# A change to a kernel

A Trainium2 kernel in raw Bass. Each change is traced through the code before it is run; then its result is given, and at the end why.

## The inputs

From the reference program:

~~~python
kernel_name = 'mk_hybrid_d1_jaxref_r8_9dc3aa'
~~~

The reference program's inputs, by name, type and shape:

~~~text
L0_attn_a_x: float32 [4, 512, 128]
L0_attn_a_W_q: float32 [64, 128]
L0_attn_a_W_k: float32 [64, 128]
L0_attn_a_W_v: float32 [1024, 128]
L0_attn_a_W_nudge: float32 [16, 4, 4]
L0_attn_a_chamber_bonus: float32 [16, 16]
L0_attn_a_W_out: float32 [128, 1024]
L0_attn_a_simple_roots: float32 [4, 4]
L0_attn_b_Wq: float32 [128, 128]
L0_attn_b_Wk: float32 [128, 128]
L0_attn_b_Wv: float32 [128, 128]
L0_attn_b_Wo: float32 [128, 128]
L0_attn_b_gn_w: float32 [128]
L0_attn_b_gn_b: float32 [128]
L0_ffn_router_DE: float32 [128, 8]
L0_ffn_w_in_shared_FD: float32 [256, 128]
L0_ffn_w_out_shared_DF: float32 [128, 256]
L0_ffn_w_swiglu_FD: float32 [256, 128]
L0_ffn_w_in_eDF: float32 [8, 128, 256]
L0_ffn_w_swiglu_eDF: float32 [8, 128, 256]
L0_ffn_w_out_eFD: float32 [8, 256, 128]
~~~

## The kernel

This version passes the check below. Parts that the changes do not touch are left out, as marked.

~~~python
import numpy as np
import concourse.bass as bass
from concourse import mybir
from contextlib import ExitStack
def hybrid_block_kernel(nc: bass.Bass, x_in: bass.AP, w_qk: bass.AP, w_qk_rows: bass.AP, fold: bass.AP,
                        w_v: bass.AP, bonus: bass.AP, w_out: bass.AP, ret_qkv: bass.AP, ret_o: bass.AP,
                        gn: bass.AP, router: bass.AP, ffn_in: bass.AP, ffn_out: bass.AP,
                        consts: bass.AP, out: bass.AP):
    F32 = mybir.dt.float32
    BF16 = mybir.dt.bfloat16
    I32 = mybir.dt.int32
    ALU = mybir.AluOpType
    ACT = mybir.ActivationFunctionType
    AX = mybir.AxisListType
    P = 128
    B, T, D = x_in.shape
    TT = T // P
    NT = B * TT
    H = 16
# ... lines 20 to 23 left out
    J = TT * H
    DK = 4
# ... lines 26 to 28 left out
    E = router.shape[1]
    U = E + 1
    FF = ffn_in.shape[1] // (2 * U)
    EPS = 1e-5
# ... lines 33 to 38 left out
    NS = -(-((2 * NT * P + E * (P - 1)) // P) // NB) * NB
# ... lines 40 to 42 left out
    with ctx:
        def sb(name, shape, dt=F32):
            return ctx.enter_context(nc.sbuf_tensor(name, shape, dt))
        def sem(name):
            return ctx.enter_context(nc.semaphore(name))
        x = sb("x", [P, NT, D])
        cst = sb("cst", [P, consts.shape[1]])
        ident = cst[:, 0:128]
        causal = cst[:, 128:256]
        groupavg = cst[:, 256:384]
        statemask = cst[:, 384:512]
        qkdecay = cst[:, 512:768]
        order = cst[:, 768:776]
        decay128 = cst[:, 832:833]
        keyheads = cst[:, 833:837]
        tileno = cst[:, 837:837 + NS]
        queryheads = cst[:, 837 + NS:841 + NS]
# ... lines 60 to 64 left out
        rqkv = sb("rqkv", [P, 3 * D])
        rwo = sb("rwo", [P, D])
        gnw = sb("gnw", [P, 2])
        wproj = sb("wproj", [P, 4 * H * DK])
        wrows = sb("wrows", [H * DK, 2 * D])
        wfold = sb("wfold", [H * DK, 2 * H * DK])
        wv = sb("wv", [P, H * DV])
        wo = sb("wo", [P, 2 * NG, D])
        slots = sb("slots", [P, 2 * NT], I32)
        expert = sb("expert", [P, NS], I32)
        ints = sb("ints", [P, E], I32)
        ones = sb("ones", [P, P])
        zrow = sb("zrow", [P, D + 2])
        homes = sb("homes", [P, 2 * NT + NS], I32)
        home = sb("home", [P, NB], I32)
# ... lines 80 to 82 left out
        nv = sb("nv", [P, 3 * J])
        ny = sb("ny", [P, 3 * J])
        nt = sb("nt", [P, 3 * J])
        xn = sb("xn", [P, TT, D])
        xnT = sb("xnT", [P, T])
# ... lines 88 to 93 left out
        qt = sb("qt", [P, T], BF16)
        kt = sb("kt", [P, T], BF16)
        o = sb("o", [P, TT, HG * DV])
        ot = sb("ot", [P, 2, T])
# ... lines 98 to 114 left out
        bT = take(T)
        mT = take(T)
# ... lines 117 to 123 left out
        btab = sb("btab", [P, H, 16])
        blo = sb("blo", [P, J, 8])
        bdf = sb("bdf", [P, J, 8])
        qpart = sb("qpart", [P, 3, J * DK], BF16)
        kpart = sb("kpart", [P, 3, J * DK], BF16)
        mpart = sb("mpart", [P, 3, J], BF16)
        bpart = sb("bpart", [P, 3, J], BF16)
        bank = [ctx.enter_context(nc.psum_tensor(f"bank{i}", [P, 512], F32)) for i in range(8)]
        names = """
            x_loaded x_rest loads loads_v loads_late consts_ready zero_set zeroed finished stored phase seen
            fold_ready proj_ready xn_ready xn_turned xnT_ready qk_done qk_out qk_used v_done v_out
            dots_ready tanh_ready sig_used bonus_ready bonus_turned max_ready max_turned max_used
            k_cleared k_parts k_placed
# ... lines 137 to 144 stand in the diff
        fetched = [sem(f"fetched{b}") for b in range(B)]
        block = ctx.enter_context(nc.Block())
        def projected(eng):
            eng.drain().then_inc(S["phase"], 1)
            eng.wait_ge(S["phase"], 4)
        QB, KB, AVB, SB = bank[6], bank[7], bank[4:6], bank[0:4]
        BLK = [0, 512, 1024, 896]
        CHUNKS = [((0, 0),), ((1, 0), (3, 384)), ((2, 0),)]
        WIDTH = [512, 512, 256]
        TINY = 1e-38
        ve = nc.vector
        def rsqrt(v, y, t):
            ve.tensor_scalar(y.bitcast(I32), v.bitcast(I32), 1, None, ALU.logical_shift_right)
            ve.drain()
            ve.tensor_scalar(y.bitcast(I32), y.bitcast(I32), -1.0, float(0x5f3759df), ALU.mult, ALU.add)
            ve.drain()
            for _ in range(3):
                ve.tensor_tensor(t, y, y, ALU.mult)
                ve.drain()
                ve.scalar_tensor_tensor(t, t, -0.5, v, ALU.mult, ALU.mult)
                ve.drain()
                ve.scalar_tensor_tensor(y, t, 1.5, y, ALU.add, ALU.mult)
                ve.drain()
        def layernorm_stats(tiles):
# ... lines 169 to 175 left out
            inverse_deviations(slice(tiles[0], tiles[-1] + 1))
        def inverse_deviations(own):
            ve.tensor_scalar(nv[:, own], mv[:, own, 1], EPS, None, ALU.add)
            ve.drain()
            rsqrt(nv[:, own], lninv[:, own], nt[:, own])
        def normalise(b, outs, at=None):
            for t in range(TT):
                j = bass.ds(b * TT + t, 1)
                k = j if at is None else bass.ds(at + t, 1)
                last = ve.tensor_scalar(outs(t), x[:, j, :].rearrange("p a d -> p (a d)"),
                                        mv[:, k, 0:1].rearrange("p a d -> p (a d)"), lninv[:, k],
                                        ALU.subtract, ALU.mult)
            return last
        def normalise_early(b, part, rows):
            if part == 0:
                for t in range(TT):
                    ve.bn_stats(st6[:, t, :], x[:, bass.ds(b * TT + t, 1), :].rearrange("p a d -> p (a d)"))
                ve.drain()
                for t in range(TT):
                    ve.bn_aggr(mv[:, t, :], st6[:, t, :])
                ve.drain()
            elif part == 1:
                inverse_deviations(slice(0, TT))
                ve.drain()
            elif part == 2:
                normalise(b, lambda t: rows[:, 0, bass.ds(b * TT + t, 1), 0:D].rearrange("p a d -> p (a d)"),
                          at=0).then_inc(S["x_static"], 1)
        late_room = qks[:, :, :].rearrange("p s n -> p (s n)").bitcast(F32)
        rows_of = [v.rearrange("p (k t w) -> p k t w", k=2, t=NT)
                   for v in (big[:, 0:2 * NT * RW], late_room[:, STEPS * TT * P - 2 * NT * RW:STEPS * TT * P])]
        assert NT * RW <= NG * TT * HG * VW
        def proj_pe(pe):
            te = nc.tensor
            def project(b):
                pe.wait_ge(S["xn_ready"], b + 1)
                pe.sem_inc(S["seen"], 1)
                for t in range(TT):
                    last = te.transpose(bank[0][:, t * P:(t + 1) * P], xn[:, t, :], ident)
# ... lines 214 to 216 left out
                for t in range(TT):
                    last = te.matmul(bank[1 + t // 2][:, (t % 2) * 256:(t % 2) * 256 + 256],
                                     xnT[:, t * P:(t + 1) * P], wproj[:, :], start=True, stop=True)
# ... lines 220 to 222 left out
                for n in range(2 * TT):
                    pe.wait_ge(S["v_out"], b * 2 * TT + n + 1)
                    te.matmul(bank[3 + n % 2][:, :], xnT[:, (n // 2) * P:(n // 2 + 1) * P],
                              wv[:, (n % 2) * 512:(n % 2 + 1) * 512], start=True, stop=True)\
                        .then_inc(S["v_done"], 1)
            def turn_max(b):
                pe.wait_ge(S["max_ready"], b + 1)
                pe.wait_ge(S["max_used"], b + 1)
                pe.sem_inc(S["seen"], 1)
                for t in range(TT):
                    last = te.transpose(bank[6][:, t * H:(t + 1) * H], mT[0:H, t * P:(t + 1) * P],
                                        ident[0:H, 0:H])
                last.then_inc(S["max_turned"], 1)
            def turn_bonus(b):
                pe.wait_ge(S["bonus_ready"], b + 1)
                pe.sem_inc(S["seen"], 1)
                for t in range(TT):
                    last = te.transpose(bank[5][0:H, t * P:(t + 1) * P],
                                        bont[:, t * H:(t + 1) * H], ident)
# ... lines 242 to 244 left out
            te.matmul(bank[0][:, 0:64], wrows[:, 0:D], wfold[:, 0:64], start=True, stop=True)
            te.matmul(bank[0][:, 64:128], wrows[:, D:2 * D], wfold[:, 64:128], start=True, stop=True)\
                .then_inc(S["fold_ready"], 1)
            pe.wait_ge(S["proj_ready"], 1)
            pe.sem_inc(S["xn_turned"], 1)
# ... lines 250 to 259 left out
        def proj_act(act):
            se = nc.scalar
            act.wait_ge(S["fold_ready"], 1)
            se.activation(wproj[:, 128:256], bank[0][:, 0:128], ACT.Copy).then_inc(S["proj_ready"], 1)
            act.sem_inc(S["qk_out"], 1)
            act.sem_inc(S["v_out"], 2)
# ... lines 266 to 270 left out
            def copy_x(b):
                act.wait_ge(S["xn_turned"], b + 2)
                se.activation(xnT[:, :], bank[0][:, :], ACT.Copy).then_inc(S["xnT_ready"], 1)
            def copies(b):
                act.wait_ge(S["qk_done"], b + 1)
                act.wait_ge(S["qk_used"], b + 1)
                for half in range(2):
                    src = bank[1 + half][:, :].rearrange("p (t k g c) -> p t (k g) c", t=2, k=4, g=NG)
                    dst = qk.rearrange("p k (g t r) d -> p t (k g) (r d)", g=NG, t=TT)
                    dsq = sq.rearrange("p (k g t c) -> p t (k g) c", k=3, g=NG, t=TT)
                    for t in range(2):
                        se.activation(dsq[:, 2 * half + t], src[:, t, 0:3 * NG], ACT.Square)
                        last = se.activation(dst[:, 2 * half + t], src[:, t], ACT.Copy)
                last.then_inc(S["qk_out"], 1)
            def values(b, half):
                for n in range(half * TT, (half + 1) * TT):
                    act.wait_ge(S["v_done"], b * 2 * TT + n + 1)
                    for g in range(2):
                        last = se.activation(V[:, b, 2 * (n % 2) + g, n // 2, :, 0:DV],
                                             bank[3 + n % 2][:, g * 256:(g + 1) * 256]
                                             .rearrange("p (r w) -> p r w", r=HG), ACT.Copy)
                    last.then_inc(S["v_out"], 1)
            act.sem_inc(S["sig_used"], 1)
            act.wait_ge(S["k_cleared"], 1)
            def batch(b, final=False):
                copies(b)
                values(b, 0)
                values(b, 1)
                if not final:
                    copy_x(b + 1)
                tanh(b)
                act.wait_ge(S["k_parts"], b + 1)
                for slots_, i in (((0, 12, 20), 0), ((4, 16), 1), ((8,), 2)):
                    d = ks[:, bass.ds(b * NG, NG), :].rearrange("p g (q s) -> p (g q) s", s=SLOT)
                    for c in slots_:
                        last = se.activation(d[:, :, c:c + DK],
                                             kpart[:, i, :].rearrange("p (j w) -> p j w", w=DK), ACT.Copy)
                last.then_inc(S["k_placed"], 1)
# ... lines 309 to 329 left out
        def proj_pool(pool):
            ge = nc.gpsimd
# ... lines 332 to 339 left out
            ge.tensor_copy(homes[:, :], rowno).then_inc(S["zero_set"], 1)
# ... lines 341 to 348 left out
            with pool.Fori(0, B) as b:
                pool.wait_ge(S["tanh_ready"], b + 1)
                pool.sem_inc(S["seen"], 1)
# ... lines 352 to 366 left out
                pool.sem_inc(S["sig_used"], 1)
                pool.wait_ge(S["bonus_turned"], b + 1)
                pool.sem_inc(S["seen"], 1)
# ... lines 370 to 375 left out
        def proj_dve(dve):
            ve.memset(qs.rearrange("p s n -> p (s n)"), 0.0)
            dve.wait_ge(S["x_loaded"], 2 * 16)
            ve.tensor_copy(identb[:, :], ident).then_inc(S["consts_ready"], 1)
            layernorm_stats(range(TT))
            dve.sem_inc(S["qk_used"], 1)
            dve.sem_inc(S["k_placed"], 1)
            dve.sem_inc(S["max_used"], 1)
            dve.sem_inc(S["bonus_turned"], 1)
            def scale(b):
                dve.wait_ge(S["xn_turned"], b + 1)
                dve.sem_inc(S["seen"], 1)
                normalise(b, lambda t: xn[:, t, :]).then_inc(S["xn_ready"], 1)
# ... lines 389 to 392 left out
            def main(b, first=False):
# ... lines 394 to 403 left out
                ve.tensor_tensor(by4(dots), qk[:, 3], wide(rk), ALU.mult).then_inc(S["dots_ready"], 1)
# ... lines 405 to 411 left out
                dve.sem_inc(S["seen"], 1)
                split(ve, kv, kpart, res)
                dve.sem_inc(S["k_parts"], 1)
# ... lines 415 to 419 left out
            def scan(b):
                dve.wait_ge(S["bonus_turned"], b + 2)
                dve.sem_inc(S["seen"], 1)
# ... lines 423 to 427 left out
            def place_max(b):
                dve.wait_ge(S["max_turned"], b + 1)
                ve.tensor_scalar(mneg.rearrange("p (g t r) -> p t g r", g=NG, t=TT),
                                 bank[6][:, 0:J].rearrange("p (t g r) -> p t g r", t=TT, g=NG),
                                 -1.0, None, ALU.mult).then_inc(S["max_used"], 1)
# ... lines 433 to 459 left out
        def turn(te, s, to, src):
# ... lines 461 to 463 left out
            last.then_inc(S["turned"], 1)
# ... lines 465 to 472 left out
        def average(pe, te, s, g, tiles=range(TT)):
# ... lines 474 to 530 left out
        def attn_act(act):
            se = nc.scalar
            act.sem_inc(S["expd"], 4)
# ... lines 534 to 551 left out
        def attn_pool(pool):
            ge = nc.gpsimd
            def mask(s, g):
                for c, at, n in ((0, BLK[0], 1), (1, BLK[1], 2), (2, BLK[2], 1)):
                    pool.wait_ge(S["expd"], 12 * s + 3 * g + c + 5)
                    pool.sem_inc(S["seen"], 1)
# ... lines 558 to 560 left out
                    last = ge.affine_select(out=blk, in_=blk, compare_op=ALU.is_ge, fill=0.0, base=0,
                                            pattern=[[0, n], [1, P]] if n > 1 else [[1, P]],
                                            channel_multiplier=-1)
# ... lines 564 to 567 left out
        def attn_dve(dve):
            dve.sem_inc(S["normed"], 2)
            dve.sem_inc(S["added"], 1)
            def norm(s, g, first=False):
# ... lines 572 to 577 left out
                ve.tensor_tensor(o[:, :, g * DV:(g + 1) * DV], sums[:, :, 0:DV],
                                 rec[:, :].rearrange("p (t w) -> p t w", w=1).to_broadcast([P, TT, DV]),
                                 ALU.mult).then_inc(S["normed"], 1)
                ve.drain()
            def add(s):
# ... lines 583 to 587 left out
            def operands(s, c):
                dve.wait_ge(S["turned"], 2 * s + c + 1)
# ... lines 590 to 621 left out
        def room2(n):
            late[0] += n
            assert late[0] <= STEPS * TT * HG * VW
            return big[:, late[0] - n:late[0]]
# ... lines 626 to 651 left out
        def route_dve(dve, f):
# ... lines 653 to 676 left out
            ve.tensor_tensor(pick[2][:, :, :], pick[0][:, :, :], pick[1][:, :, :], ALU.add).then_inc(S["picked"], 1)
# ... lines 678 to 731 left out
        def route_pe(pe, f):
# ... lines 733 to 751 left out
            te.matmul(bank[4][:, 0:NT * E], causal, either, start=True, stop=True).then_inc(S["counted"], 1)
        def route_act(act, f):
            se = nc.scalar
            rows = rows_of[f]
            for b in range(B):
# ... lines 757 to 759 left out
                se.activation(xT2[b % 2], bank[b % 2][:, :], ACT.Copy).then_inc(S["x_copied"], 1)
# ... lines 761 to 763 left out
            se.activation(gts[:, :, :], top[:, :, :], ACT.Tanh, scale=0.5).then_inc(S["gated"], 1)
        def scatter_pool(pool, f):
            pool.wait_ge(S["routed"], f + 1)
            pool.wait_ge(S["zeroed"], 4 * 16)
            for t in range(NT):
                for k in range(2):
                    c = k * NT + t
                    nc.gpsimd.indirect_dma_start(xg[f][:, :], bass.IndirectOffsetOnAxis(slots[:, c:c + 1], 0),
                                                 rows_of[f][:, k, t, :], None).then_inc(S["scattered"], 16)
        def results_pool(pool, f):
            base = f * (NT + NS) + NT
            with pool.Fori(0, NS // NB) as i:
                for k in range(NB):
                    pool.wait_ge(S["y_copied"], base + i * NB + k + 2)
                    pool.wait_ge(S["homed"], f * NS + i * NB + k + 1)
                    pool.sem_inc(S["seen"], 1)
                    nc.gpsimd.indirect_dma_start(yg[f][:, :], bass.IndirectOffsetOnAxis(home[:, k:k + 1], 0),
                                                 ys[:, k, :], None).then_inc(stored_y[k], 16)
        def fetch_dve(dve, f, b):
            dve.wait_ge(fetched[b], 16 * 2 * (f + 1))
            for k in range(2):
                last = ve.tensor_tensor(x[:, b * TT:(b + 1) * TT, :], x[:, b * TT:(b + 1) * TT, :],
                                        back[:, b * TT:(b + 1) * TT, k, :], ALU.add)
                if k == 0:
                    ve.drain()
            return last
# ... lines 790 to 802 left out
        def units_sp(sp, f):
            for base, turns, shared in units_of(f):
# ... lines 805 to 808 left out
                with sp.Fori(0, turns) as i:
                    for k in range(NB):
                        j = i * NB + k
                        sp.wait_ge(S["u_copied"], base + j + 1)
# ... lines 813 to 822 left out
        def units_pe(pe, f):
# ... lines 824 to 826 left out
            for base, turns, shared in units_of(f):
# ... lines 828 to 834 left out
                def turn_x(i, k):
                    pe.wait_ge(loaded[k], 16 * (base // NB + i + 1))
                    pe.wait_ge(S["u_copied"], base + i * NB + k + NB - 1)
                    te.transpose(XTB[k % 2][:, 0:P], xs[:, k, 0:D], ident).then_inc(S["u_turned"], 1)
                def mid(i, k, w):
                    pe.wait_ge(S["u_copied"], base + i * NB + k + 1 + NB)
                    pe.wait_ge(S["hidden"], base + i * NB + k + 1)
                    te.matmul(MID[k][:, :], xT[:, k, :], wff[:, w, :], start=True, stop=True)\
                        .then_inc(S["mids"], 1)
                def turn_h(i, k):
                    pe.wait_ge(S["hidden"], base + i * NB + k + 1 + NB)
                    pe.wait_ge(S["h_copied"], base + i * NB + k + 1)
                    for c in range(2):
                        last = te.transpose(HTB[:, c * P:(c + 1) * P], hid[:, k, c * P:(c + 1) * P], ident)
                    last.then_inc(S["h_turned"], 1)
                def down(i, k, w):
                    pe.wait_ge(S["h_copied"], base + i * NB + k + 2)
                    pe.wait_ge(S["y_copied"], base + i * NB + k + 1)
# ... lines 853 to 856 left out
                def slot(i, k, first, final):
                    if k < NB - 1:
                        turn_x(i, k + 1)
                    elif not final:
                        turn_x(i + 1, 0)
                    mid(i, k, whose[k])
                    if not first or k >= 2:
                        turn_h(*ago(i, k, 2))
                    if not first or k >= 3:
# ... lines 866 to 868 left out
                    elif not final:
# ... lines 870 to 879 left out
        def units_act(act, f):
            se = nc.scalar
            if f == 0:
                act.sem_inc(S["h_copied"], 1)
            for base, turns, shared in units_of(f):
                def copy_h(i, k):
                    act.wait_ge(S["h_turned"], base + i * NB + k + 1)
                    se.activation(hT[:, k, :], HTB[:, 0:FF], ACT.Copy).then_inc(S["h_copied"], 1)
                def slot(i, k, first, final):
                    act.wait_ge(S["mids"], base + i * NB + k + 1)
                    se.activation(tan[:, k, :], MID[k][:, 0:FF], ACT.Tanh, scale=0.5 if shared else gate[:, k, 0:1])\
                        .then_inc(S["tanhs"], 1)
                    if not first or k >= 2:
                        copy_h(*ago(i, k, 2))
                    if not shared and (not first or k >= 3):
                        result(*ago(i, k, 3))
                def result(i, k):
                    if not (f == 0 and isinstance(i, int) and i == 0):
                        act.wait_ge(stored_y[k], 16 * (f * NS // NB + i))
                    act.wait_ge(S["downs"], base + i * NB + k + 1)
                    se.activation(ys[:, k, :], OUTB[:, 0:D], ACT.Copy).then_inc(S["y_copied"], 1)
# ... lines 901 to 908 left out
        def units_dve(dve, f):
            if f == 0:
                dve.sem_inc(S["hidden"], NB)
                dve.sem_inc(S["y_copied"], 1)
                dve.sem_inc(S["u_copied"], NB)
            for base, turns, shared in units_of(f):
                def copy_x(i, k):
                    dve.wait_ge(S["u_turned"], base + i * NB + k + 1)
                    ve.tensor_copy(gate[:, k, 0:2], xs[:, k, D:D + 2])
                    if not shared:
                        ve.tensor_copy(gate[:, k, 2:3].bitcast(I32), xs[:, k, D + 2:RW].bitcast(I32))
                    ve.tensor_copy(xT[:, k, :], XTB[k % 2][:, 0:P]).then_inc(S["u_copied"], 1)
                def hide(i, k):
                    dve.wait_ge(S["tanhs"], base + i * NB + k + 1)
                    ve.scalar_tensor_tensor(tan[:, k, :], tan[:, k, :], 1.0, MID[k][:, 0:FF], ALU.add, ALU.mult)
                    ve.drain()
                    ve.scalar_tensor_tensor(hid[:, k, :], tan[:, k, :], 0.5 if shared else gate[:, k, 1:2],
                                            MID[k][:, FF:2 * FF], ALU.mult, ALU.mult).then_inc(S["hidden"], 1)
                def result(i, k):
                    dve.wait_ge(S["downs"], base + i * NB + k + 1)
                    xj = x[:, i * NB + k, :]
                    ve.tensor_tensor(xj, xj, OUTB[:, 0:D], ALU.add).then_inc(S["y_copied"], 1)
                def keep_home(i, k):
                    if not (f == 0 and isinstance(i, int) and i == 0):
                        dve.wait_ge(stored_y[k], 16 * (f * NS // NB + i))
                    ve.tensor_copy(home[:, k:k + 1], gate[:, k, 2:3].bitcast(I32)).then_inc(S["homed"], 1)
                def slot(i, k, first, final):
                    if k < NB - 1:
                        copy_x(i, k + 1)
                    elif not final:
                        copy_x(i + 1, 0)
                    if not shared and (not first or k >= 2):
                        keep_home(*ago(i, k, 2))
                    if not first or k >= 1:
                        hide(*ago(i, k, 1))
                    if shared and (not first or k >= 3):
                        result(*ago(i, k, 3))
                copy_x(0, 0)
                unit_loop(dve, turns, slot)
                hide(turns - 1, NB - 1)
                if not shared:
                    keep_home(turns - 1, NB - 2)
                    keep_home(turns - 1, NB - 1)
                for k in range(NB - 3, NB):
                    if shared:
# ... lines 954 to 998 stand in the diff
                ve.tensor_tensor(state, STB[:, 0:D], statemask, ALU.mult).then_inc(S["r_state"], 1)
# ... lines 1000 to 1005 stand in the diff
        def r_norm_dve(dve, b, n, part):
            if part == 0:
                dve.wait_ge(S["r_ycopied"], b + 1)
                ve.bn_stats(st6[:, NT, :], y)
                ve.drain()
                ve.bn_aggr(st[:, 8:10], st6[:, NT, :]).then_inc(S["r_stats"], 1)
                ve.drain()
            elif part == 1:
                dve.wait_ge(S["r_avg"], 2 * b + 1)
                ve.tensor_copy(st[:, 2:4], YB[n][:, 0:2])
                ve.drain()
                ve.tensor_tensor(dev, st[:, 8:9], mu, ALU.subtract)
                ve.drain()
                ve.tensor_tensor(dev, dev, dev, ALU.mult).then_inc(S["r_stats"], 1)
                ve.drain()
            elif part == 2:
# ... lines 1022 to 1031 stand in the diff
                ve.tensor_scalar(zT, y, aa, bb, ALU.mult, ALU.add).then_inc(S["r_z"], 1)
        def r_add_dve(dve, b, n):
            dve.wait_ge(S["r_out"], b + 1)
            xb = x[:, bass.ds(b * TT, TT), :]
            ve.tensor_tensor(xb, xb, YB[n][:, :].rearrange("p (t d) -> p t d", t=TT), ALU.add)\
                .then_inc(S["r_added"], 1)
        assert B == 4
        def retain_loop(eng, batch):
            batch(0, 0, True, False)
            with eng.Fori(0, (B - 2) // RS) as i:
                for n in (1, 0):
# ... lines 1043 to 1087 stand in the diff
                if part_ != 1:
                    normalise_early(B - 2, (0, None, 1, 2)[part_], rows_of[1])
            r_add_dve(dve, B - 1, (B - 1) % RS)
# ... lines 1091 to 1156 stand in the diff
            te.matmul(YB[n][:, at], groupavg, src, start=True, stop=True).then_inc(S["r_avg"], 1)
        def r_out_pe(pe, te, b, n):
            pe.wait_ge(S["r_z"], b + 1)
            for t in range(TT):
                last = te.matmul(YB[n][:, t * P:(t + 1) * P], zT[:, t * P:(t + 1) * P], rwo[:, :],
                                 start=True, stop=True)
            last.then_inc(S["r_out"], 1)
        def retain_pe(pe):
            te = nc.tensor
            def batch(b, n, first, final):
                o_ = 1 - n
# ... lines 1168 to 1240 stand in the diff
            x_src = x_in.rearrange("b (t p) d -> p b t d", p=P)
            for dst, src in ((x[:, 0:TT, :], x_src[:, 0]), (cst[:], consts)):
                sp.dma_start(dst, src).then_inc(S["x_loaded"], 16)
            early = ((wproj[:, 0:2 * H * DK], w_qk), (wrows[:], w_qk_rows), (wfold[:], fold),
                     (btab[:], bonus.partition_broadcast(P)), (wv[:], w_v))
            for dst, src in early[0:3]:
                sp.dma_start(dst, src).then_inc(S["loads"], 16)
            for b in range(1, B):
                sp.dma_start(x[:, b * TT:(b + 1) * TT, :], x_src[:, b]).then_inc(S["x_rest"], 16)
            for dst, src in early[3:]:
                sp.dma_start(dst, src).then_inc(S["loads_v"], 16)
            late = ((wo[:], w_out), (wr[:], router), (wff[:], ffn_in), (wfo[:], ffn_out),
                    (rqkv[:], ret_qkv), (rwo[:], ret_o), (gnw[:], gn))
# ... lines 1254 to 1256 left out
            for f in range(2):
# ... lines 1258 to 1261 left out
                with nc.allow_non_contiguous_dma(reason="a word of each slot's row"):
                    sp.dma_start(slot_rows[:, :, D + 2:RW].bitcast(I32),
# ... lines 1264 to 1273 left out
        def _(pe):
# ... lines 1275 to 1283 left out
        def _(act):
# ... lines 1285 to 1293 left out
        def _(pool):
# ... lines 1295 to 1303 left out
        def _(dve):
# ... lines 1305 to 1312 left out
            for b in range(B):
                fetch_dve(dve, 1, b).then_inc(S["finished"], 1)
def host_layout(i):
    H, DK, D, P, E = 16, 4, 128, 128, 8
    NT = i["L0_attn_a_x"].size // D // P
    NS = -(-((2 * NT * P + E * (P - 1)) // P) // 4) * 4
# ... lines 1319 to 1322 left out
    a["w_qk"] = np.concatenate([wq.T, wk.T], 1)
    a["w_qk_rows"] = np.concatenate([wq, wk], 1)
    fold = np.zeros((H * DK, 2 * H * DK), np.float32)
    for h in range(H):
        s = slice(h * DK, (h + 1) * DK)
        fold[s, s] = f("L0_attn_a_W_nudge")[h]
        fold[s, slice(H * DK + h * DK, H * DK + (h + 1) * DK)] = f("L0_attn_a_simple_roots").T
    a["fold"] = fold
    a["w_v"] = f("L0_attn_a_W_v").T
    a["bonus"] = f("L0_attn_a_chamber_bonus")
    a["w_out"] = f("L0_attn_a_W_out").T.reshape(8, P, D).transpose(1, 0, 2)
    a["ret_qkv"] = np.concatenate([f(f"L0_attn_b_W{n}").T for n in "qkv"], 1)
    a["ret_o"] = f("L0_attn_b_Wo").T
# ... lines 1336 to 1338 left out
    pairs.append(np.concatenate([f("L0_ffn_w_in_shared_FD").T, f("L0_ffn_w_swiglu_FD").T], 1))
    a["ffn_in"] = np.concatenate(pairs, 1)
    outs = [f("L0_ffn_w_out_eFD")[e] for e in range(E)] + [f("L0_ffn_w_out_shared_DF").T]
    a["ffn_out"] = np.concatenate([w.reshape(2, P, D).transpose(1, 0, 2).reshape(P, 2 * D) for w in outs], 1)
    gam = 1.0 - 2.0 ** (-5.0 - np.arange(H) * (8.0 / H))
    ch = np.repeat(gam, D // H)
    tok = np.arange(P)[:, None]
# ... lines 1346 to 1367 left out
~~~

## The check

Each version is built for the chip and then run in the instruction-level simulator with its race detector on. The run must end, and the outputs must be finite and agree with the reference within bounds. A version can fail by a data race, a semaphore race, a deadlock, NaN or inf, wrong values, a read of memory that it has not written, or a refusal by the build. The simulator fills memory that was never written with NaN and refuses most reads of bytes that still belong to an earlier tile. The race detector takes semaphore waits and drains, with what follows from them, as order. Queue order serves between TensorE's matmuls and transposes, except in the row-tile case below; on another engine it does not order a compute instruction's write after an earlier compute instruction's read, whatever the distance. It also counts as data races, when nothing orders them, two engines on one PSUM bank and 32-partition quadrant, reads included; two matmuls from different row tiles of one tiling mode into one bank and quadrant; and two Pool instructions in which different Q7 cores both read or both write the same 16 partitions, the cores being counted from each operand's start partition. A wait on an engine's compute instruction covers its earlier compute instructions. Most reads of SBUF or PSUM bytes last written under another tensor's name are refused, padding included.

## Change 1, to the kernel above

~~~diff
--- before.py
+++ after.py
@@ -137,8 +137,8 @@
             turned operands scored expd masked averaged normed o_turned o_copied outed added
             x_static x_turned x_copied x_kept f_scored picked counted gated mapped routed scattered
             u_turned u_copied mids tanhs hidden h_turned h_copied downs y_copied homed
-            r_zeroed r_xn r_turned r_xT r_qk r_v r_vspread r_decayed r_opT r_op r_opq r_scored r_masked
-            r_kv r_state r_summed r_ycopied r_stats r_avg r_var r_affine r_z r_out r_added"""
+            r_zeroed r_xn r_turned r_tables r_xT r_proj r_vspread r_decayed r_op r_scored r_masked r_copied r_selected
+            r_kv r_state r_applied r_summed r_ycopied r_stats r_avg r_var r_affine r_z r_out r_added"""
         S = {n: sem(n) for n in names.split()}
         loaded = [sem(f"loaded{k}") for k in range(4)]
         stored_y = [sem(f"stored_y{k}") for k in range(4)]
@@ -954,45 +954,40 @@
                         result(turns - 1, k)
         late[0] = 0
         RS = 2
-        qk_d = room2(RS * TT * 2 * D).rearrange("p (n t c) -> p n t c", n=RS, t=TT)
+        k_d = room2(RS * T).rearrange("p (n t c) -> p n t c", n=RS, t=TT)
+        v_tok = room2(RS * T).rearrange("p (n t c) -> p n t c", n=RS, t=TT)
         qT = room2(RS * T).rearrange("p (n c) -> p n c", n=RS)
-        qR = room2(RS * 4 * T).rearrange("p (n t r c) -> p n t r c", n=RS, t=TT, r=4)
-        kT = room2(RS * 4 * T).rearrange("p (n m c) -> p n m c", n=RS, m=4)
-        sT = room2(2 * H * P).rearrange("p (n m r q) -> p n m r q", n=2, m=4, r=4)
+        kT = room2(RS * T).rearrange("p (n c) -> p n c", n=RS)
+        qm = room2(RS * 4 * T).rearrange("p (n t m c) -> p n t m c", n=RS, t=TT, m=4)
+        sT = room2(2 * H * P).rearrange("p (n r m q) -> p n r m q", n=2, r=4, m=4)
         state = room2(D)
         stmp = room2(D)
+        decT = room2(2 * P).rearrange("p (k c) -> p k c", k=2)
+        half = room2(1)
         vm = room[:, 0:RS * TT * 4 * D].rearrange("p (n t m c) -> p n t m c", n=RS, t=TT, m=4)
         y = room[:, RS * TT * 4 * D:RS * TT * 4 * D + T]
         zT = room[:, RS * TT * 4 * D + T:RS * TT * 4 * D + 2 * T]
         st = sb("st", [P, 16])
-        SCB, YB, STB, QKB, VB = (bank[1], bank[2]), (bank[0], bank[7]), bank[5], (bank[4], bank[6]), bank[3]
-        def newton(e, v, y_, t):
-            e.tensor_scalar(y_.bitcast(I32), y_.bitcast(I32), -1.0, float(0x5f3759df), ALU.mult, ALU.add)
-            e.drain()
-            for _ in range(3):
-                e.tensor_tensor(t, y_, y_, ALU.mult)
-                e.drain()
-                e.tensor_tensor(t, t, v, ALU.mult)
-                e.drain()
-                e.tensor_scalar(t, t, -0.5, 1.5, ALU.mult, ALU.add)
-                e.drain()
-                e.tensor_tensor(y_, t, y_, ALU.mult)
-                e.drain()
+        SCB, YB, STB, PRB = (bank[1], bank[2], bank[5], bank[6]), (bank[0], bank[7]), bank[4], bank[3]
+        BY_DVE, BY_ACT = (0, 1), (2, 3)
         mu, avar, dev, msq, aa, bb = (st[:, i:i + 1] for i in range(2, 8))
         def r_scale_dve(dve, b):
             normalise(b, lambda t: xn[:, t, :]).then_inc(S["r_xn"], 1)
-        def r_decay_dve(dve, b, n, c):
-            dve.wait_ge(S["r_qk"], 2 * b + c + 1)
-            ve.tensor_tensor(qk_d[:, n, 2 * c:2 * c + 2, :],
-                             QKB[c][:, :].rearrange("p (t c) -> p t c", t=2),
-                             qkdecay.rearrange("p (t c) -> p t c", t=1).to_broadcast([P, 2, 2 * D]),
+        def r_decay_dve(dve, b, n, part):
+            dve.wait_ge(S["r_proj"], 4 * b + part + 1)
+            to, table = ((qT[:, n, :].rearrange("p (t c) -> p t c", t=TT), decT[:, 0, :]),
+                         (kT[:, n, :].rearrange("p (t c) -> p t c", t=TT), decT[:, 1, :]),
+                         (k_d[:, n, :, :], qkdecay[:, D:2 * D]))[part]
+            ve.tensor_tensor(to, PRB[:, :].rearrange("p (t c) -> p t c", t=TT),
+                             table.rearrange("p (t c) -> p t c", t=1).to_broadcast([P, TT, D]),
                              ALU.mult).then_inc(S["r_decayed"], 1)
-        def r_mask_dve(dve, b, t, m):
-            dve.wait_ge(S["r_scored"], (b * TT + t) * 4 + m + 1)
-            ve.tensor_tensor(sT[:, t % 2, m, :, :],
-                             SCB[m % 2][:, :].rearrange("p (h q) -> p h q", h=4),
-                             causal.rearrange("p (h q) -> p h q", h=1).to_broadcast([P, 4, P]),
-                             ALU.mult).then_inc(S["r_masked"], 1)
+        def r_mask_dve(dve, b, t):
+            dve.wait_ge(S["r_scored"], b * TT + t + 1)
+            for r in BY_DVE:
+                ve.tensor_tensor(sT[:, t % 2, r, :, :],
+                                 SCB[r][:, :].rearrange("p (h q) -> p h q", h=4),
+                                 causal.rearrange("p (h q) -> p h q", h=1).to_broadcast([P, 4, P]),
+                                 ALU.mult).then_inc(S["r_masked"], 1)
         def r_state_dve(dve, b, t):
             dve.wait_ge(S["r_kv"], b * (TT - 1) + t + 1)
             if t == 0:
@@ -1000,6 +995,7 @@
             else:
                 ve.tensor_tensor(stmp, STB[:, 0:D], statemask, ALU.mult)
                 ve.drain()
+                dve.wait_ge(S["r_applied"], b * (TT - 1) + t)
                 ve.scalar_tensor_tensor(state, state, decay128, stmp, ALU.mult, ALU.add)\
                     .then_inc(S["r_state"], 1)
             ve.drain()
@@ -1022,10 +1018,8 @@
                 dve.wait_ge(S["r_avg"], 2 * b + 2)
                 ve.tensor_copy(msq, YB[n][:, 2:3])
                 ve.drain()
-                ve.scalar_tensor_tensor(nv[:, TT:TT + 1], msq, EPS, avar, ALU.add, ALU.add)
-                ve.drain()
-                ve.tensor_scalar(ny[:, TT:TT + 1].bitcast(I32), nv[:, TT:TT + 1].bitcast(I32), 1, None,
-                                 ALU.logical_shift_right).then_inc(S["r_var"], 1)
+                ve.scalar_tensor_tensor(nv[:, TT:TT + 1], msq, EPS, avar, ALU.add, ALU.add)\
+                    .then_inc(S["r_var"], 1)
                 ve.drain()
             else:
                 dve.wait_ge(S["r_affine"], b + 1)
@@ -1043,45 +1037,46 @@
                     batch(i * RS + 2 - n, n, False, False)
             batch(B - 1, 1, False, True)
         def retain_dve(dve):
-            dve.sem_inc(S["r_masked"], 2)
             def batch(b, n, first, final):
                 o_ = 1 - n
                 for t in range(TT):
-                    for r in range(4):
-                        if t < TT - 1:
-                            r_mask_dve(dve, b, t + 1, r)
-                        elif not final:
-                            r_mask_dve(dve, b + 1, 0, r)
-                        if r == 0 and t > 0:
-                            r_state_dve(dve, b, t - 1)
-                        if not final:
-                            if (t, r) == (0, 0):
-                                r_scale_dve(dve, b + 1)
-                            if (t, r) in ((1, 1), (1, 3)):
-                                r_decay_dve(dve, b + 1, o_, r // 2)
-                        if not first:
-                            if (t, r) in ((0, 1), (1, 0), (2, 0), (3, 0)):
-                                r_norm_dve(dve, b - 1, o_, t)
-                            if (t, r) == (3, 2):
-                                r_add_dve(dve, b - 1, o_)
-                        if n == 0 and not first or final:
-                            if (t, r) in ((0, 3), (1, 2), (2, 2)):
-                                normalise_early(b - 2, t, rows_of[1])
+                    if t > 0:
+                        r_state_dve(dve, b, t - 1)
+                    if t < TT - 1:
+                        r_mask_dve(dve, b, t + 1)
+                    elif not final:
+                        r_mask_dve(dve, b + 1, 0)
+                    if not final:
+                        if t == 0:
+                            r_scale_dve(dve, b + 1)
+                        elif t == 1:
+                            r_decay_dve(dve, b + 1, o_, 0)
+                            r_decay_dve(dve, b + 1, o_, 1)
+                        elif t == 2:
+                            r_decay_dve(dve, b + 1, o_, 2)
+                    if not first:
+                        r_norm_dve(dve, b - 1, o_, t)
+                        if t == TT - 1:
+                            r_add_dve(dve, b - 1, o_)
+                    if (n == 0 and not first or final) and t < TT - 1:
+                        normalise_early(b - 2, t, rows_of[1])
                 ve.drain()
             fetch_dve(dve, 0, 0)
             ve.drain()
             layernorm_stats(range(TT))
             ve.drain()
             r_scale_dve(dve, 0)
-            for b in range(1, B):
+            fetch_dve(dve, 0, 1)
+            for part in range(3):
+                if part == 0:
+                    dve.wait_ge(S["r_tables"], 1)
+                r_decay_dve(dve, 0, 0, part)
+            for b in range(2, B):
                 fetch_dve(dve, 0, b)
-            for c in range(2):
-                r_decay_dve(dve, 0, 0, c)
+            r_mask_dve(dve, 0, 0)
             ve.drain()
             layernorm_stats(range(TT, NT))
             ve.drain()
-            for r in range(4):
-                r_mask_dve(dve, 0, 0, r)
             retain_loop(dve, batch)
             for part_ in range(4):
                 r_norm_dve(dve, B - 1, (B - 1) % RS, part_)
@@ -1091,66 +1086,89 @@
             ve.drain()
         def retain_pool(pool):
             ge = nc.gpsimd
+            def select(b, t):
+                for i, r in enumerate(BY_ACT):
+                    pool.wait_ge(S["r_copied"], (b * TT + t) * len(BY_ACT) + i + 1)
+                    pool.sem_inc(S["seen"], 1)
+                    ge.affine_select(out=sT[:, t % 2, r, :, :], in_=sT[:, t % 2, r, :, :], compare_op=ALU.is_ge,
+                                     fill=0.0, base=0, pattern=[[0, 4], [1, P]], channel_multiplier=-1)\
+                        .then_inc(S["r_selected"], 1)
             def affine(b):
                 pool.wait_ge(S["r_var"], b + 1)
                 pool.sem_inc(S["seen"], 1)
-                newton(ge, nv[:, TT:TT + 1], ny[:, TT:TT + 1], nt[:, TT:TT + 1])
+                ge.tensor_tensor(ny[:, TT:TT + 1], nv[:, TT:TT + 1], half, ALU.pow)
+                pool.drain()
                 ge.tensor_tensor(aa, ny[:, TT:TT + 1], gnw[:, 0:1], ALU.mult)
                 pool.drain()
                 ge.tensor_tensor(bb, mu, aa, ALU.mult)
                 pool.drain()
                 ge.tensor_tensor(bb, gnw[:, 1:2], bb, ALU.subtract).then_inc(S["r_affine"], 1)
                 pool.drain()
+            def batch(b, n, first, final):
+                for t in range(TT):
+                    if t < TT - 1:
+                        select(b, t + 1)
+                    elif not final:
+                        select(b + 1, 0)
+                    if t == 2 and not first:
+                        affine(b - 1)
+            ge.memset(half, -0.5)
             ge.memset(room[:, 0:RS * TT * 4 * D], 0.0).then_inc(S["r_zeroed"], 1)
-            with pool.Fori(0, B) as b:
-                affine(b)
+            select(0, 0)
+            retain_loop(pool, batch)
+            affine(B - 1)
         def r_turn_pe(pe, te, b):
             pe.wait_ge(S["r_xn"], b + 1)
+            pe.wait_ge(S["r_vspread"], b + 1)
             for t in range(TT):
-                last = te.transpose(VB[:, t * P:(t + 1) * P], xn[:, t, :], ident)
+                last = te.transpose(PRB[:, t * P:(t + 1) * P], xn[:, t, :], ident)
             last.then_inc(S["r_turned"], 1)
-        def r_project_pe(pe, te, b, c):
-            if c == 0:
+        def r_project_pe(pe, te, b, part):
+            if part == 0:
                 pe.wait_ge(S["r_xT"], b + 1)
-                pe.wait_ge(S["r_opq"], b + 1)
-            for t in (2 * c, 2 * c + 1):
-                last = te.matmul(QKB[c][:, (t % 2) * 2 * D:(t % 2 + 1) * 2 * D], xnT[:, t * P:(t + 1) * P],
-                                 rqkv[:, 0:2 * D], start=True, stop=True)
-            last.then_inc(S["r_qk"], 1)
-            if c == 1:
+            else:
+                pe.wait_ge(S["r_decayed"], 3 * b + part)
+            if part < 2:
+                last = te.matmul(PRB[:, :], rqkv[:, part * D:(part + 1) * D], xnT[:, :], start=True, stop=True)
+            else:
                 for t in range(TT):
-                    last = te.matmul(VB[:, t * P:(t + 1) * P], xnT[:, t * P:(t + 1) * P], rqkv[:, 2 * D:3 * D],
-                                     start=True, stop=True)
-                last.then_inc(S["r_v"], 1)
-        def r_operands_pe(pe, te, b, n):
-            pe.wait_ge(S["r_decayed"], 2 * b + 2)
-            for c in range(2):
-                for t in range(TT):
-                    last = te.transpose(QKB[c][:, t * P:(t + 1) * P], qk_d[:, n, t, c * D:(c + 1) * D], ident)
-                last.then_inc(S["r_opT"], 1)
-        def r_score_pe(pe, te, b, n, t, m):
-            pe.wait_ge(S["r_masked"], (b * TT + t) * 4 + m + 1)
-            te.matmul(SCB[m % 2][:, :], kT[:, n, m, t * P:(t + 1) * P],
-                      qR[:, n, t, :, :].rearrange("p r c -> p (r c)"), start=True, stop=True)\
-                .then_inc(S["r_scored"], 1)
-        def r_average_pe(pe, te, b, n, t, r):
+                    last = te.matmul(PRB[:, t * P:(t + 1) * P], xnT[:, t * P:(t + 1) * P],
+                                     rqkv[:, (part - 1) * D:part * D], start=True, stop=True)
+            last.then_inc(S["r_proj"], 1)
+        def r_score_pe(pe, te, b, n, t):
+            if t == 0:
+                pe.wait_ge(S["r_op"], b + 1)
+                pe.wait_ge(S["r_decayed"], 3 * b + 2)
+            pe.wait_ge(S["r_masked"], (b * TT + t) * len(BY_DVE) + len(BY_DVE))
+            pe.wait_ge(S["r_copied"], (b * TT + t) * len(BY_ACT))
+            for r in range(4):
+                own = slice(32 * r, 32 * r + 32)
+                last = te.matmul(SCB[r][:, :], kT[own, n, t * P:(t + 1) * P],
+                                 qm[own, n, t, :, :].rearrange("p m c -> p (m c)"), start=True, stop=True)
+            last.then_inc(S["r_scored"], 1)
+        def r_average_pe(pe, te, b, n, t):
             tok = slice(t * P, (t + 1) * P)
-            if r == 0:
-                pe.wait_ge(S["r_masked"], (b * TT + t) * 4 + 4 + 2)
-                pe.sem_inc(S["seen"], 1)
+            if t == 0:
+                pe.wait_ge(S["r_vspread"], b + 2)
+            pe.wait_ge(S["r_masked"], (b * TT + t + 2) * len(BY_DVE))
+            pe.wait_ge(S["r_selected"], (b * TT + t + 1) * len(BY_ACT))
             for m in range(4):
-                last = te.matmul(YB[n][32 * r:32 * r + 32, tok], vm[:, n, t, m, 32 * r:32 * r + 32],
-                                 sT[:, t % 2, m, r, :], start=(m == 0), stop=(m == 3 and t == 0))
-            if t > 0 and r == 3:
+                for r in range(4):
+                    last = te.matmul(YB[n][32 * r:32 * r + 32, tok], vm[:, n, t, m, 32 * r:32 * r + 32],
+                                     sT[:, t % 2, r, m, :], start=(m == 0), stop=(m == 3 and t == 0))
+            if t > 0:
                 pe.wait_ge(S["r_state"], b * (TT - 1) + t)
                 last = te.matmul(YB[n][:, tok], state, qT[:, n, tok], start=False, stop=True)
-            if t == TT - 1 and r == 3:
-                last.then_inc(S["r_summed"], 1)
+                last.then_inc(S["r_applied"], 1)
+            if t == TT - 1:
+                pe.sem_inc(S["r_summed"], 1)
         def r_state_pe(pe, te, b, n, t):
-            for m in range(4):
-                last = te.matmul(STB[:, 0:D], qk_d[:, n, t, D:2 * D], vm[:, n, t, m, :],
-                                 start=(m == 0), stop=(m == 3))
-            last.then_inc(S["r_kv"], 1)
+            if t == 0:
+                pe.wait_ge(S["r_decayed"], 3 * b + 3)
+                pe.wait_ge(S["r_vspread"], b + 2)
+            pe.wait_ge(S["r_state"], b * (TT - 1) + t)
+            te.matmul(STB[:, 0:D], k_d[:, n, t, :], v_tok[:, n, t, :], start=True, stop=True)\
+                .then_inc(S["r_kv"], 1)
         def r_stat_pe(pe, te, b, n, part_):
             pe.wait_ge(S["r_stats"], 2 * b + part_ + 1)
             src, at = ((st[:, 8:10], slice(0, 2)), (st[:, 4:5], slice(2, 3)))[part_]
@@ -1168,73 +1186,90 @@
                 if not first:
                     pe.wait_ge(S["r_added"], b)
                 for t in range(TT):
-                    for r in range(4):
-                        if t < TT - 1:
-                            r_score_pe(pe, te, b, n, t + 1, r)
-                        elif not final:
-                            pe.wait_ge(S["r_op"], 4 * (b + 1) + r + 1)
-                            r_score_pe(pe, te, b + 1, o_, 0, r)
-                        if (t, r) == (0, 0):
-                            pe.wait_ge(S["r_vspread"], b + 1)
-                        r_average_pe(pe, te, b, n, t, r)
-                        if r == 3 and t < TT - 1:
-                            r_state_pe(pe, te, b, n, t)
-                        if not final:
-                            if (t, r) == (0, 2):
-                                r_turn_pe(pe, te, b + 1)
-                            if (t, r) in ((1, 0), (1, 2)):
-                                r_project_pe(pe, te, b + 1, r // 2)
-                            if (t, r) == (2, 0):
-                                r_operands_pe(pe, te, b + 1, o_)
-                        if not first:
-                            if (t, r) in ((0, 3), (1, 3)):
-                                r_stat_pe(pe, te, b - 1, o_, t)
-                            if (t, r) == (3, 1):
-                                r_out_pe(pe, te, b - 1, o_)
+                    if t < TT - 1:
+                        r_score_pe(pe, te, b, n, t + 1)
+                    elif not final:
+                        r_score_pe(pe, te, b + 1, o_, 0)
+                    if t < TT - 1:
+                        r_state_pe(pe, te, b, n, t)
+                    if not final and t in (1, 2):
+                        r_project_pe(pe, te, b + 1, 2 * (t - 1))
+                    r_average_pe(pe, te, b, n, t)
+                    if not final:
+                        if t == 0:
+                            r_turn_pe(pe, te, b + 1)
+                        elif t in (1, 2):
+                            r_project_pe(pe, te, b + 1, 2 * (t - 1) + 1)
+                    if not first:
+                        if t < 2:
+                            r_stat_pe(pe, te, b - 1, o_, t)
+                        elif t == TT - 1:
+                            r_out_pe(pe, te, b - 1, o_)
+            for k in range(2):
+                last = te.transpose(STB[:, k * P:(k + 1) * P], qkdecay[:, k * D:(k + 1) * D], ident)
+            last.then_inc(S["r_turned"], 1)
             r_turn_pe(pe, te, 0)
-            for c in range(2):
-                r_project_pe(pe, te, 0, c)
-            r_operands_pe(pe, te, 0, 0)
-            for r in range(4):
-                pe.wait_ge(S["r_op"], r + 1)
-                r_score_pe(pe, te, 0, 0, 0, r)
+            for part in range(4):
+                r_project_pe(pe, te, 0, part)
+            r_score_pe(pe, te, 0, 0, 0)
             retain_loop(pe, batch)
             for part_ in range(2):
                 r_stat_pe(pe, te, B - 1, (B - 1) % RS, part_)
             r_out_pe(pe, te, B - 1, (B - 1) % RS)
         def retain_act(act):
             se = nc.scalar
-            act.sem_inc(S["r_opq"], 1)
             act.sem_inc(S["r_added"], 1)
+            act.sem_inc(S["r_masked"], len(BY_DVE))
+            act.sem_inc(S["r_vspread"], 1)
             act.wait_ge(S["r_zeroed"], 1)
-            def prepare(b, n):
-                act.wait_ge(S["r_turned"], b + 1)
-                se.activation(xnT[:, :], VB[:, :], ACT.Copy).then_inc(S["r_xT"], 1)
-                act.wait_ge(S["r_v"], b + 1)
-                vs = VB[:, :].rearrange("p (t r m c) -> p t m r c", t=TT, r=4, m=4)
+            def copies(b, t):
+                act.wait_ge(S["r_scored"], b * TT + t + 1)
+                for r in BY_ACT:
+                    se.activation(sT[:, t % 2, r, :, :].rearrange("p m q -> p (m q)"), SCB[r][:, :], ACT.Copy)\
+                        .then_inc(S["r_copied"], 1)
+            def turned(b):
+                act.wait_ge(S["r_turned"], b + 2)
+                se.activation(xnT[:, :], PRB[:, :], ACT.Copy).then_inc(S["r_xT"], 1)
+            def queries(b, n, heads):
+                act.wait_ge(S["r_decayed"], 3 * b + 1)
+                for m in heads:
+                    last = se.activation(qm[:, n, :, m, :], qT[:, n, :].rearrange("p (t c) -> p t c", t=TT),
+                                         ACT.Copy, scale=keyheads[:, m:m + 1])
+                if 3 in heads:
+                    last.then_inc(S["r_op"], 1)
+            def values(b, n):
+                act.wait_ge(S["r_proj"], 4 * b + 4)
+                se.activation(v_tok[:, n, :, :].rearrange("p t c -> p (t c)"), PRB[:, :], ACT.Copy)
+                vs = PRB[:, :].rearrange("p (t r m c) -> p t m r c", t=TT, r=4, m=4)
                 for m in range(4):
                     last = se.activation(vm[:, n, :, m, :].rearrange("p t (r m c) -> p t m r c", r=4, m=4)[:, :, m],
                                          vs[:, :, m], ACT.Copy)
                 last.then_inc(S["r_vspread"], 1)
-                act.wait_ge(S["r_opT"], 2 * b + 1)
-                for r in range(4):
-                    se.activation(qR[:, n, :, r, :], QKB[0][:, :].rearrange("p (t c) -> p t c", t=TT), ACT.Copy,
-                                  scale=queryheads[:, r:r + 1])
-                act.wait_ge(S["r_opT"], 2 * b + 2)
-                for m in range(4):
-                    if m == 3:
-                        se.activation(qT[:, n, :], QKB[0][:, :], ACT.Copy)
-                    se.activation(kT[:, n, m, :], QKB[1][:, :], ACT.Copy, scale=keyheads[:, m:m + 1])\
-                        .then_inc(S["r_op"], 1)
-                act.sem_inc(S["r_opq"], 1)
             def batch(b, n, first, final):
-                if not final:
-                    prepare(b + 1, 1 - n)
+                for t in range(TT):
+                    if t < TT - 1:
+                        copies(b, t + 1)
+                    elif not final:
+                        copies(b + 1, 0)
+                    if not final:
+                        if t == 0:
+                            turned(b + 1)
+                        elif t == 1:
+                            queries(b + 1, 1 - n, (0, 1))
+                        elif t == 2:
+                            queries(b + 1, 1 - n, (2, 3))
+                        else:
+                            values(b + 1, 1 - n)
                 act.wait_ge(S["r_summed"], b + 1)
                 if not first:
                     act.wait_ge(S["r_z"], b)
                 se.activation(y, YB[n][:, :], ACT.Copy).then_inc(S["r_ycopied"], 1)
-            prepare(0, 0)
+            act.wait_ge(S["r_turned"], 1)
+            se.activation(decT.rearrange("p k c -> p (k c)"), STB[:, 0:2 * P], ACT.Copy).then_inc(S["r_tables"], 1)
+            turned(0)
+            queries(0, 0, (0, 1, 2, 3))
+            values(0, 0)
+            copies(0, 0)
             retain_loop(act, batch)
         @block.sync
         def _(sp):
~~~

### Trace

1. Hunks in diff order.
 - Names: drops r_qk, r_v, r_opT, r_opq; adds r_tables, r_proj, r_copied, r_selected, r_applied.
 - Buffers: k_d, v_tok, qT, kT, qm, sT, state, stmp, decT, half in `big`; SCB banks 1, 2, 5, 6; STB bank 4; PRB bank 3; YB banks 0 and 7.
 - DVE: three decays per batch, masks r = 0, 1, a wait on r_applied, and r_var moved to nv.
 - DVE schedule: one group per t.
 - Pool: affine_select on r = 2, 3, and a pow with `half`.
 - PE: turn, four projections through PRB, row-tiled scores, average, one-matmul state; r_summed moves to `pe.sem_inc`.
 - ACT: score copies, query masking, values, y copy.

2. Space. k_d, v_tok, qT and kT take 1024 words each, qm and sT 4096 each, state and stmp 256 together, decT 256, half 1: 12801 words. The old total was 2048+1024+4096+4096+4096+256 = 15616, so `room2`'s assertion still holds. There is one semaphore more.

3. Table transposes. PE turns both parts of qkdecay into STB[:, 0:256], r_turned = 1. ACT waits for 1 and copies to decT, r_tables = 1; DVE waits for it before the first decay. Could r_state_pe(0,0) overwrite bank 4 while ACT reads it? It waits r_decayed >= 3, which follows r_tables, so that is ordered. Whether bank 4 still has a reader from the preceding FFN phase depends on XTB's definition, which is left out.

4. PRB traffic for batch b. r_turn waits r_vspread >= b+1 (initial 1 plus b values), turned waits r_turned >= b+2, part 0 waits r_xT >= b+1, parts 1 to 3 wait r_decayed >= 3b+part, and values waits r_proj >= 4b+4. For b = 0 these are 1, 2, 1, {1, 2, 3}, 4; for b = 1 they are 2, 3, 2, {4, 5, 6}, 8. Each overwrite of bank 3 follows the read before it.

5. Scores. Row tile r reads partitions 32r to 32r+31 and writes SCB[r]. Do two row tiles meet in one bank? No: r maps to banks 1, 2, 5, 6 one to one. score(b,t) waits r_masked >= 2(4b+t)+2, with the initial 2 from ACT, so DVE's masks through t-1 are done; r_copied >= 2(4b+t) covers ACT's copies through t-1. The first wait, r_masked >= 2, can be met only by ACT's increments, since DVE masks only after r_scored. No semaphore race there.

6. sT slot reuse. copies(b,2) writes slot 0, last read by average(b,0). ACT waits r_scored for (b,2), and PE issues that score after average(b,0); TensorE matmuls complete in program order as the Trainium skill's TensorE page states, so the wait covers the reads. The masks use the same wait. select waits for each copy, and average waits r_selected >= 2(4b+t+1).

7. Values. qT is feature by token times a turned table; qm masks one head m of each quadrant; each score contracts 32 features. sT is [r][m][q] and average uses vm[..., m, 32r:32r+32] with sT[r, m]. The select keeps q - p >= 0, the same triangle as causal. Groups for the four r lie in separate quadrants, so their starts do not clear one another. Finished columns lose only bits, and the state term for tile t follows immediately with start=False. These agree.

8. Is there a deadlock at the state chain? For b = 0: PE t=0 gives r_kv 1; DVE t=1 gives r_state 1; PE t=1 state waits 1 and gives r_kv 2; average(0,1) waits r_state 1 and gives r_applied 1; DVE t=2 waits r_kv 2 and r_applied 1 and gives r_state 2; PE t=2 waits 2. For b = 1, t = 1 the counts are r_state 4 and r_applied 4. DVE t=1 decays parts 0 and 1, produced around average(b,1), whose mask and selection are from earlier trips. It advances.

9. The normalisation chain in batch b for b-1: ycopied b, stats 2b-1, avg 2b-1, stats 2b, avg 2b, var b, affine b, z b, out b, added. Pool's affine comes after select(b,3) at t=2, and select(b,3) needs only ACT's copies at t=2. DVE part 3 at t=3 follows. PE of the next batch waits r_added. In the final batch the `final` branches drop the next score, turn and projections together. No cycle.

10. `half`. Pool memsets it, then memsets room with r_zeroed; ACT's copies follow r_zeroed and Pool's selects wait on r_copied, so the first pow is ordered after the memset. Both operands are in SBUF. The Trainium skill does not say whether Pool takes pow in a tensor_tensor. Pool reads nv after r_var, and DVE rewrites nv after r_affine.

11. YB handover. Before: `if t == TT - 1 and r == 3: last.then_inc(S["r_summed"], 1)`, carried by the final matmul. Now `last.then_inc(S["r_applied"], 1)` takes the matmul's increment, and then `pe.sem_inc(S["r_summed"], 1)` stands alone. ACT does `act.wait_ge(S["r_summed"], b + 1)` and reads all of YB[n]. Does the lone increment imply completion? The Trainium skill's PSUM page says a sequencer-only increment waits just for earlier instructions to be dispatched, and that a standalone one belongs on a drain. None is here.

12. Does another wait close it? For b = 0, ACT's latest PE waits are r_scored 5 for (1,0) and r_proj 8, both issued before average(0,3). r_summed 1 is the only later one, and batch 0 skips r_z. In later batches r_z >= b is for batch b-1. It comes through r_out_pe(b-1) waits and DVE; PE issues r_out after average(b,3), but r_z precedes r_out, and its inputs r_stats, r_avg and r_affine come from earlier trips. r_applied for t=3 is waited on by nobody before ACT's read. So the last matmuls into YB[n][:, 384:512] and ACT's whole-bank read are unordered, in banks 0 and 7, all four quadrants.

13. Earlier `pe.sem_inc(S["seen"], 1)` calls hand over no data, and the old lone `act.sem_inc(S["r_opq"], 1)` was backed by r_op on the activation itself. They do not vouch for this one.

14. Remaining places. k_d[1-n] and qT[1-n] are rewritten after waits on PE work issued past their last readers. normalise_early keeps its parts in order, with the batch-end drain between r_add and the statistics. The early fetch of batch 1 touches other x columns than batch 0's.

15. Ranking. The counts advance and values agree; the legality of pow and step 3's hidden bank stay open. The fault met first is in batch 0: ACT's copy of YB[0] against PE's last state matmul, ordered only by a sequencer increment. The forecast is a data race on PSUM, with the reservation that the detector might credit the lone increment with PE's earlier matmuls.

Verdict before the run: it fails with a data race (chance of passing: 30 in 100).

### Result

The version failed with a data race.

~~~text
PsumBankConflict: PSUM bank conflict (core 0): Activation READ(bank0) and the earlier PE WRITE(bank0) both use PSUM bank 0, partitions 0-31, and nothing orders them: the earlier instruction is PE instruction #1868 and engine Activation is only synchronized with PE instructions through #1851.
Prior Instruction I-2173 :  PE Matmult wait:S[r_state]>=3 out=[dt.float32@bank0_set+384:[[512, 128], [1, 128]]] in=[dt.float32@big_set+2432:[[16640, 128], [1, 128]], dt.float32@big_set+12288:[[16640, 128], [1, 128]]] start_tensor_calc=False stop_tensor_calc=True tile_size=(128, 128) tile_position=(0, 0)  update:S[r_applied]++1
Current Instruction I-4223 : ACT Activation wait:S[r_summed]>=1 out=[dt.float32@probs_set+4096:[[5120, 128], [1, 512]]] in=[dt.float32@bank0_set:[[512, 128], [1, 512]], 0, 1, 0] func=ActivationFunctionType.Copy  update:S[r_ycopied]++1
~~~

## Trying a fix

Steps 11 and 12 found it. The message's PE matmul, instruction #1868, updates `r_applied` at columns 384 onward of bank 0. ACT's whole-bank read waits `r_summed` >= 1, a lone sequencer increment, and is ordered only through PE #1851. The count that completion raises, `r_applied`, has to be ACT's wait.

~~~diff
--- before.py
+++ after.py
@@ -1161,6 +1161,4 @@
                 last = te.matmul(YB[n][:, tok], state, qT[:, n, tok], start=False, stop=True)
                 last.then_inc(S["r_applied"], 1)
-            if t == TT - 1:
-                pe.sem_inc(S["r_summed"], 1)
         def r_state_pe(pe, te, b, n, t):
             if t == 0:
@@ -1261,5 +1259,5 @@
                         else:
                             values(b + 1, 1 - n)
-                act.wait_ge(S["r_summed"], b + 1)
+                act.wait_ge(S["r_applied"], (b + 1) * (TT - 1))
                 if not first:
                     act.wait_ge(S["r_z"], b)
~~~

Each batch raises `r_applied` TT - 1 = 3 times, so 3(b + 1) is reached only when the t = 3 state matmul completes, and that covers the earlier writes to YB[n]. All increments come from PE in order, and DVE's waits stay as they are. PE needs nothing from that copy before issuing the matmul, so no cycle arises. The remaining risk is what the first fault hid: Pool's `ALU.pow` and the later normalisation chain. Chance of passing: 77 in 100.

The patched version passed the check.

The pass confirms that waiting for `r_applied` at 3(b + 1) orders ACT's copy after the last matmul into `YB[n]`; the patched version was not run on a chip. This cures the fault and gives up nothing of the change. `r_summed` stays as an unused name. Another place to mend is the PE side: `pe.drain().then_inc(S["r_summed"], 1)` would also signal completion, untested here.

## Why change 1 failed

The Trainium skill's PSUM page decides it: a semaphore op run by the sequencer waits only for the dispatch of earlier instructions, so with no drain or covering wait before it, completion has to ride on the matmul, on a later matmul that covers it, or on a drain. Before the change `r_summed` rode on the final matmul, which covered every earlier one. By that page a chip is exposed too, since a same-bank collision can return wrong data with an error status (not run).

The trace in hindsight. The forecast of failure was right. Step 11 decided it, and step 12's "r_scored 5" agrees with #1851: `r_average_pe(0, 3)` issues 16 value matmuls and one state matmul, the gap of 17, so #1851 is likely the last score matmul of batch 1, tile 0.

One clause in step 12 is false: r_z "comes through r_out_pe(b-1) waits and DVE". DVE posts `r_z` after `r_affine`, and `r_out_pe` is what waits for it. The conclusion holds without it.

The message settles step 15's reservation: the lone increment brings no credit for those 17 matmuls. The patched version keeps the `ALU.pow` of step 10 and the table transposes into bank 4 of step 3, so the build and simulator accept both; step 3's doubt rested on left-out lines. The pass says nothing about a chip.

To carry over. When a matmul's increment is given to a new semaphore and the old one becomes a standalone `sem_inc`, check whether its waiter reads or overwrites what that matmul writes, or overwrites what it reads, with no other wait that orders the two. An increment on the sequencer with no covering wait or drain of its engine before it signals only dispatch, so a completion that the waiter needs must ride on the matmul, on a later matmul that covers it, on a drain, or on an increment behind a wait or drain that covers it.
